# A change to a kernel

A Trainium2 kernel in Tile. Each change is traced through the code before it is run; then its result is given, and at the end why.

## The inputs

From the reference program:

~~~python
kernel_name = 'mk_macaron_d1_jaxref_r4_0ed17a'
~~~

The reference program's inputs, by name, type and shape:

~~~text
L0_attn_x: float32 [4, 1024, 512]
L0_attn_W_in: float32 [2048, 512]
L0_attn_conv_w: float32 [1024, 4]
L0_attn_conv_b: float32 [1024]
L0_attn_Wx: float32 [160, 1024]
L0_attn_dt_ln_w: float32 [128]
L0_attn_b_ln_w: float32 [16]
L0_attn_c_ln_w: float32 [16]
L0_attn_Wdt: float32 [1024, 128]
L0_attn_dt_bias: float32 [1024]
L0_attn_A: float32 [1024, 16]
L0_attn_D: float32 [1024]
L0_attn_Wout: float32 [512, 1024]
L0_ffn_gate_w: float32 [1408, 512]
L0_ffn_up_w: float32 [1408, 512]
L0_ffn_down_w: float32 [512, 1408]
L0_ffn_gate_s: float32 [1408]
L0_ffn_up_s: float32 [1408]
L0_ffn_down_s: float32 [512]
~~~

## The kernel

This version passes the check below.

~~~python
from contextlib import ExitStack
import concourse.bass as bass
import concourse.tile as tile
from concourse import mybir
from concourse.masks import make_identity
from concourse._compat import with_exitstack
F32 = mybir.dt.float32
AF = mybir.ActivationFunctionType
ALU = mybir.AluOpType
PSUM = bass.MemoryType.PSUM
P = 128
B, L, H = 4, 1024, 512
I, N, K, R = 1024, 16, 4, 128
INTER = 1408
EPS = 1e-5
KH = H // P
NI = I // P
NF = INTER // P
T = 256
J = T // P
CPB = L // T
NCS = B * CPB
Q = 32
S = P // Q
NS = N // S
BC = 2 * N
RO = R + BC
HEAD = 10
LEAD = 13
BEGUN = 7
THREE = (1, 3, 5, 8, 10, 12)
RING = 15
@with_exitstack
def macaron_kernel(ctx: ExitStack, tc: tile.TileContext, a: dict, out: bass.AP):
    nc = tc.nc
    const = ctx.enter_context(tc.tile_pool(name="const", bufs=1))
    small = ctx.enter_context(tc.tile_pool(name="small", bufs=4))
    p1 = ctx.enter_context(tc.tile_pool(name="p1", bufs=1))
    p2 = ctx.enter_context(tc.tile_pool(name="p2", bufs=2))
    p3 = ctx.enter_context(tc.tile_pool(name="p3", bufs=3))
    p4 = ctx.enter_context(tc.tile_pool(name="p4", bufs=4))
    p8 = ctx.enter_context(tc.tile_pool(name="p8", bufs=8))
    ring = ctx.enter_context(tc.tile_pool(name="ring", bufs=RING))
    dram = ctx.enter_context(tc.tile_pool(name="scratch", bufs=1, space=bass.MemoryType.DRAM))
    dram4 = ctx.enter_context(tc.tile_pool(name="scratch4", bufs=4, space=bass.MemoryType.DRAM))
    ps_a = ctx.enter_context(tc.tile_pool(name="ps_a", bufs=4, space=PSUM))
    ps_y = ctx.enter_context(tc.tile_pool(name="ps_y", bufs=1, space=PSUM))
    ps_m = ctx.enter_context(tc.tile_pool(name="ps_m", bufs=3, space=PSUM))
    yps = ps_y.tile([P, 2, T], F32, name="yps")
    ident = const.tile([P, P], F32, name="ident")
    make_identity(nc, ident)
    neg_half = const.tile([P, 4], F32, name="neg_half")
    nc.gpsimd.memset(neg_half, -0.5)
    fold = const.tile([P, Q], F32, name="fold")
    nc.vector.tensor_tensor(fold, ident[:, 0:Q], ident[:, Q : 2 * Q], ALU.add)
    for s in range(2, S):
        nc.vector.tensor_tensor(fold, fold, ident[:, s * Q : (s + 1) * Q], ALU.add)
    gate_s = const.tile([P, NF], F32, name="gate_s")
    up_s = const.tile([P, NF], F32, name="up_s")
    conv_w = const.tile([P, NI, K], F32, name="conv_w")
    conv_b = const.tile([P, NI], F32, name="conv_b")
    dt_b = const.tile([P, NI], F32, name="dt_b")
    d_w = const.tile([P, NI], F32, name="d_w")
    a_w = const.tile([P, NI * S, NS], F32, name="a_w")
    ln_w = const.tile([P, RO], F32, name="ln_w")
    ds2 = const.tile([P, H], F32, name="ds2")
    w_x = const.tile([P, NI, RO], F32, name="w_x")
    w_dt = const.tile([P, I], F32, name="w_dt")
    state = const.tile([P, NI * S, NS], F32, name="state")
    g_all = const.tile([P, NI, T], F32, name="g")
    back = const.tile([P, KH, K - 1], F32, name="back")
    def load_small():
        nc.scalar.dma_start(out=gate_s, in_=a["gate_s"])
        nc.scalar.dma_start(out=up_s, in_=a["up_s"])
        for t, n in ((conv_w, "conv_w"), (conv_b, "conv_b"), (dt_b, "dt_bias"), (d_w, "D"), (a_w, "A")):
            nc.scalar.dma_start(out=t, in_=a[n])
        for o, n, m in ((0, "dt_ln_w", R), (R, "b_ln_w", N), (R + N, "c_ln_w", N)):
            nc.scalar.dma_start(out=ln_w[:, o : o + m], in_=a[n].partition_broadcast(P))
        nc.scalar.dma_start(out=ds2, in_=a["down_s"].partition_broadcast(P))
        nc.vector.tensor_scalar(ds2, ds2, 0.5, None, ALU.mult)
    def load(**kw):
        return tc.keep_in_program_order(nc.sync.dma_start(**kw))
    def load_resident():
        load(out=w_x, in_=a["Wx"].rearrange("(k p) o -> p k o", p=P))
        load(out=w_dt, in_=a["Wdt"])
    class Work:
        def __init__(self, cost, vector, emit, blocks=(), until=None, settled=False):
            self.cost, self.vector, self.emit, self.settled = cost, vector, emit, settled
            self.blocks, self.until = blocks, until or self
    queue = []
    given, held = {}, {}
    def fetch():
        while queue and sum(map(len, held.values())) < LEAD:
            w = queue[0]
            got = given.setdefault(id(w), [])
            name, it = w.blocks[len(got)]
            t = ring.tile([P, H], F32, tag="w", name=f"w_{name}")
            load(out=t, in_=a[name][it])
            got.append(t)
            held.setdefault(id(w.until), []).append(t)
            if len(got) == len(w.blocks):
                queue.pop(0)
    stores = []
    def store(out, in_):
        stores.append([0, out, in_])
    def write(age=0):
        while stores and stores[0][0] >= age:
            _, out, in_ = stores.pop(0)
            load(out=out, in_=in_)
    pin = tc.keep_in_program_order
    deferred = []
    def defer(parts, emit):
        deferred.append([parts, emit])
    def passed(entries):
        for e in entries:
            e[0] -= 1
        while deferred and deferred[0][0] <= 0:
            deferred.pop(0)[1]()
    def settle():
        while deferred:
            deferred.pop(0)[1]()
    def do(w):
        if w.settled:
            settle()
        before = list(deferred) if w.cost else []
        if w.blocks:
            got = given.pop(id(w))
            assert len(got) == len(w.blocks)
            w.emit(got)
        else:
            w.emit()
        passed(before)
        held.pop(id(w), None)
        fetch()
        for x in stores:
            x[0] += 1
        write(2)
    NOTHING = Work(0, 0, lambda: None)
    def then(f, *args):
        return Work(0, 0, lambda: f(*args))
    def cols(t):
        return t.rearrange("p (k o) -> p k o", k=KH)
    x1 = [dram.tile([P, H], F32, name=f"x1_{r}") for r in range(B * L // P)]
    x2 = [dram.tile([P, H], F32, name=f"x2_{r}") for r in range(B * L // P)]
    def stats(src, name):
        stt = small.tile([P, nc.vector.BN_STATS_DIM], F32, tag="st", name=f"st{name}")
        mv = small.tile([P, nc.vector.BN_AGGR_DIM], F32, tag="mv", name=f"mv{name}")
        ve = small.tile([P, 1], F32, tag="ve", name=f"ve{name}")
        rs = small.tile([P, 1], F32, tag="rs", name=f"rs{name}")
        nb = small.tile([P, 1], F32, tag="nb", name=f"nb{name}")
        nc.vector.bn_stats(stt, src)
        nc.vector.bn_aggr(mv, stt)
        xn = p3.tile([P, H], F32, tag="xn", name=f"xn{name}")
        def roots():
            pin(nc.gpsimd.tensor_scalar(ve, mv[:, 1:2], EPS, None, ALU.add))
            pin(nc.gpsimd.tensor_tensor(rs, ve, neg_half[:, 0:1], ALU.pow))
            pin(nc.gpsimd.tensor_scalar(nb, mv[:, 0:1], rs, -1.0, ALU.mult, ALU.mult))
        left = [roots, lambda: pin(nc.scalar.activation(xn, src, AF.Identity, bias=nb, scale=rs))]
        def more():
            if left:
                left.pop(0)()
                defer(1, more)
        defer(1, more)
        return xn, left
    def flip(cell, dst, name, more=lambda: None):
        xn, left = cell
        while left:
            left.pop(0)()
        tp = ps_m.tile([P, KH, P], F32, tag="mm", name=f"tp{name}")
        for k in range(KH):
            nc.tensor.transpose(tp[:, k, :], xn[:, k * P : (k + 1) * P], ident)
        def out_of():
            pin(nc.scalar.copy(dst, tp))
            more()
        defer(1, out_of)
    class FFN:
        def __init__(self, name, tiles):
            self.name, self.tiles = name, tiles
            self.n = len(tiles) * P
            self.x = {}
        def load(self):
            if any(stage == 2 for stage, _ in self.tiles):
                settle()
                write()
            for t, (stage, r) in enumerate(self.tiles):
                if t in self.x:
                    continue
                x = self.x[t] = p8.tile([P, H], F32, tag="xf", name=f"xf{self.name}_{t}")
                load(out=x, in_=a["x"][r * P : (r + 1) * P, :] if stage == 1 else x2[r])
        def stats(self, t):
            return stats(self.x[t], f"f{self.name}_{t}")
        def flip(self, xn, t):
            if not hasattr(self, "xT"):
                self.xT = p1.tile([P, KH, 2 * T], F32, tag="fxT", name=f"fxT{self.name}")
            flip(xn, self.xT[:, :, t * P : (t + 1) * P], f"f{self.name}_{t}")
        def product(self, name, it, t):
            o = ps_m.tile([P, 2 * T], F32, tag="mm", name=f"{name}{self.name}_{it}")
            w = cols(t)
            for k in range(KH):
                nc.tensor.matmul(
                    o[:, : self.n], lhsT=w[:, k, :], rhs=self.xT[:, k, : self.n],
                    start=(k == 0), stop=(k == KH - 1),
                )
            return o[:, : self.n]
        def gate(self):
            self.done = 0
            def part(it):
                def emit(w):
                    if it == 0:
                        self.hd = p1.tile([P, NF, 2 * T], F32, tag="hd", name=f"hd{self.name}")
                    gp = self.product("gate_w", it, w[0])
                    nc.scalar.activation(
                        self.hd[:, it, : self.n], gp, AF.Copy, scale=gate_s[:, it : it + 1]
                    )
                    if it % 4 == 3 or it == NF - 1:
                        h = self.hd[:, self.done : it + 1, : self.n]
                        nc.scalar.activation(h, h, AF.Silu)
                        self.done = it + 1
                return Work(KH * self.n, 0, emit, [("gate_w", it)], settled=it == 0)
            return [part(it) for it in range(NF)]
        def up(self):
            def part(it):
                def emit(w):
                    up = self.product("up_w", it, w[0])
                    h = self.hd[:, it, : self.n]
                    nc.vector.scalar_tensor_tensor(h, up, up_s[:, it : it + 1], h, ALU.mult, ALU.mult)
                return Work(KH * self.n, self.n, emit, [("up_w", it)])
            return [part(it) for it in range(NF)]
        def down(self):
            wd = []
            def part(t):
                def emit(w=None):
                    wd.extend(w or [])
                    nm = f"{self.name}_{t}"
                    op = ps_m.tile([P, H], F32, tag="mm", name=f"fo{nm}")
                    for it in range(NF):
                        nc.tensor.matmul(
                            op, lhsT=self.hd[:, it, t * P : (t + 1) * P], rhs=wd[it],
                            start=(it == 0), stop=(it == NF - 1),
                        )
                    x = self.x[t]
                    tmp = p2.tile([P, H], F32, tag="tmp", name=f"tmp{nm}")
                    stage, r = self.tiles[t]
                    def scaled():
                        pin(nc.vector.tensor_tensor(tmp, op, ds2, ALU.mult))
                        defer(1, added)
                    def added():
                        pin(nc.gpsimd.tensor_tensor(x, x, tmp, ALU.add))
                        store(x1[r] if stage == 1 else out[r * P : (r + 1) * P, :], x)
                    defer(1, scaled)
                return Work(NF * H, H, emit, [("down_w", it) for it in range(NF)] if t == 0 else ())
            r = [part(t) for t in range(len(self.tiles))]
            r[0].until, r[0].settled = r[-1], True
            return r
    st = {k: {} for k in range(NCS)}
    def prep_load(k):
        settle()
        write()
        for j in range(J):
            x = st[k]["xi", j] = p4.tile([P, H], F32, tag="xi", name=f"xi{k}_{j}")
            load(out=x, in_=x1[k * J + j])
    def prep_stats(k, j):
        return stats(st[k]["xi", j], f"m{k}_{j}")
    def prep_flip(k, j, xn):
        if j == 0:
            st[k]["xnT"] = p1.tile([P, KH, K - 1 + T], F32, tag="xnT", name=f"mxT{k}")
        xnT = st[k]["xnT"]
        def edges():
            if j == 0 and k % CPB == 0:
                pin(nc.gpsimd.memset(xnT[:, :, 0 : K - 1], 0.0))
            elif j == 0:
                pin(nc.gpsimd.tensor_copy(xnT[:, :, 0 : K - 1], back))
            if j == J - 1:
                pin(nc.gpsimd.tensor_copy(back, xnT[:, :, T : T + K - 1]))
        o = K - 1 + j * P
        flip(xn, xnT[:, :, o : o + P], f"m{k}_{j}", edges)
    def prep_conv(k):
        def part(i):
            def emit(w):
                if i == 0:
                    st[k]["u"] = p2.tile([P, NI, T], F32, tag="u", name=f"u{k}")
                u = st[k]["u"]
                hp = ps_m.tile([P, 512], F32, tag="mm", name=f"hp{k}_{i}")
                w = cols(w[0])
                for kk in range(KH):
                    nc.tensor.matmul(
                        hp[:, : K - 1 + T], lhsT=w[:, kk, :], rhs=st[k]["xnT"][:, kk, :],
                        start=(kk == 0), stop=(kk == KH - 1),
                    )
                nc.scalar.activation(
                    u[:, i, :], hp[:, 0:T], AF.Identity,
                    bias=conv_b[:, i : i + 1], scale=conv_w[:, i, 0:1],
                )
                def taps():
                    for q in range(1, K):
                        pin(nc.vector.scalar_tensor_tensor(
                            u[:, i, :], hp[:, q : q + T], conv_w[:, i, q : q + 1], u[:, i, :],
                            ALU.mult, ALU.add,
                        ))
                    if i == NI - 1:
                        defer(1, lambda: pin(nc.scalar.activation(u, u, AF.Silu)))
                defer(1, taps)
            return Work(KH * T, 4 * T, emit, [("W_in", i)], settled=i == 0)
        return [part(i) for i in range(NI)]
    def prep_params(k):
        d = st[k]
        sn = [None] * J
        parts = ((0, R), (R, N), (R + N, N))
        def product(j):
            def emit():
                if j == 0:
                    d["sp"] = ps_m.tile([P, J, T], F32, tag="mm", name=f"sp{k}")
                sp = d["sp"]
                for i in range(NI):
                    nc.tensor.matmul(
                        sp[:, j, :RO], lhsT=d["u"][:, i, j * P : (j + 1) * P], rhs=w_x[:, i, :],
                        start=(i == 0), stop=(i == NI - 1),
                    )
                if j == J - 1:
                    scaled(sp)
            return Work(NI * RO, H, emit, settled=j == 0)
        def scaled(sp):
            todo = []
            for j in range(J):
                nm = f"{k}_{j}"
                sq = p1.tile([P, RO], F32, tag="sq", name=f"sq{nm}")
                ss = small.tile([P, 3], F32, tag="ss", name=f"ss{nm}")
                rr = small.tile([P, 3], F32, tag="rr", name=f"rr{nm}")
                sn[j] = p2.tile([P, RO], F32, tag="sn", name=f"sn{nm}")
                for q, (o, m) in enumerate(parts):
                    nc.scalar.activation(
                        sq[:, o : o + m], sp[:, j, o : o + m], AF.Square, accum_out=ss[:, q : q + 1]
                    )
                nc.gpsimd.tensor_scalar(ss[:, 0:1], ss[:, 0:1], 1.0 / R, EPS, ALU.mult, ALU.add)
                nc.gpsimd.tensor_scalar(ss[:, 1:3], ss[:, 1:3], 1.0 / N, EPS, ALU.mult, ALU.add)
                nc.gpsimd.tensor_tensor(rr, ss, neg_half[:, 0:3], ALU.pow)
                todo.append((j, rr))
            def weigh():
                for j, rr in todo:
                    for q, (o, m) in enumerate(parts):
                        pin(nc.vector.scalar_tensor_tensor(
                            sn[j][:, o : o + m], sp[:, j, o : o + m], rr[:, q : q + 1],
                            ln_w[:, o : o + m], ALU.mult, ALU.mult,
                        ))
            defer(1, weigh)
        def turn():
            tsT = d["tsT"] = p1.tile([P, T], F32, tag="tsT", name=f"tsT{k}")
            bcT = p1.tile([BC, T], F32, tag="bcT", name=f"bcT{k}")
            t1 = ps_m.tile([P, 2, T], F32, tag="mm", name=f"t1{k}")
            for j in range(J):
                c = slice(j * P, (j + 1) * P)
                nc.tensor.transpose(t1[:, 0, c], sn[j][:, 0:R], ident)
                nc.tensor.transpose(t1[0:BC, 1, c], sn[j][:, R:RO], ident)
            nc.vector.tensor_copy(tsT, t1[:, 0, :])
            nc.vector.tensor_copy(bcT, t1[0:BC, 1, :])
            row = dram4.tile([BC // S, S, T], F32, tag="bcd", name=f"bcd{k}")
            load(out=row.rearrange("g s t -> (g s) t"), in_=bcT)
            bc = d["bc"] = p2.tile([P, BC // S, T], F32, tag="bc", name=f"bc{k}")
            for s in range(S):
                load(
                    out=bc[s * Q : (s + 1) * Q],
                    in_=row[:, s, :].unsqueeze(0).to_broadcast([Q, BC // S, T]),
                )
            d["ready"] = True
        return [product(j) for j in range(J)] + [NOTHING, Work(2 * J * P, H, turn, settled=True)]
    def head(k, i):
        d = st[k]
        nm = f"{k}_{i}"
        dp = ps_m.tile([P, 2, T], F32, tag="mm", name=f"dp{nm}")
        z = p1.tile([P, 2, T], F32, tag="z", name=f"z{nm}")
        e = p1.tile([P, 2, T], F32, tag="e", name=f"e{nm}")
        lg = p1.tile([P, 2, T], F32, tag="lg", name=f"lg{nm}")
        dd = p2.tile([P, 2, 2, T], F32, tag="dd", name=f"dd{nm}")
        de = dd[:, :, 0, :]
        def products():
            for q in range(2):
                nc.tensor.matmul(
                    dp[:, q, :], lhsT=w_dt[:, (i + q) * P : (i + q + 1) * P], rhs=d["tsT"],
                    start=True, stop=True,
                )
        def split():
            for q in range(2):
                b = dt_b[:, i + q : i + q + 1]
                pin(nc.scalar.activation(z[:, q, :], dp[:, q, :], AF.Abs, bias=b))
                pin(nc.scalar.activation(dd[:, q, 0, :], dp[:, q, :], AF.Relu, bias=b))
        def logs():
            pin(nc.scalar.activation(z, z, AF.Exp, scale=-1.0))
            pin(nc.scalar.activation(lg, z, AF.Ln, bias=1.0))
        def correct():
            pin(nc.gpsimd.tensor_tensor(e, e, z, ALU.subtract))
            pin(nc.gpsimd.tensor_tensor(lg, lg, e, ALU.subtract))
        def complete():
            pin(nc.gpsimd.tensor_tensor(de, de, lg, ALU.add))
            pin(nc.gpsimd.tensor_tensor(dd[:, :, 1, :], de, d["u"][:, i : i + 2, :], ALU.mult))
            d["dd", i] = dd[:, 0]
            d["dd", i + 1] = dd[:, 1]
        return [
            products,
            split,
            logs,
            lambda: pin(nc.gpsimd.tensor_scalar(e, z, 1.0, 1.0, ALU.add, ALU.subtract)),
            correct,
            complete,
        ]
    def rows(k, i):
        row = st[k]["row", i] = dram4.tile([S, Q, 2 * T], F32, tag="row", name=f"row{k}_{i}")
        load(out=row.rearrange("j p t -> (j p) t"), in_=st[k]["dd", i].rearrange("p a t -> p (a t)"))
    def spread(k, i):
        rep = st[k]["rep", i] = p2.tile([P, S, 2, T], F32, tag="rep", name=f"rep{k}_{i}")
        for s in range(S):
            load(
                out=rep[s * Q : (s + 1) * Q].rearrange("p j a t -> p j (a t)"),
                in_=st[k]["row", i].rearrange("j p t -> p j t"),
            )
    def gate(k):
        def part(i):
            def emit(w):
                assert k == 0 or ("gated", i) in st[k - 1]
                gp = ps_m.tile([P, 512], F32, tag="mm", name=f"gp{k}_{i}")
                w = cols(w[0])
                for kk in range(KH):
                    nc.tensor.matmul(
                        gp[:, :T], lhsT=w[:, kk, :], rhs=st[k]["xnT"][:, kk, K - 1 :],
                        start=(kk == 0), stop=(kk == KH - 1),
                    )
                nc.scalar.copy(g_all[:, i, :], gp[:, :T])
                if i == NI - 1:
                    nc.scalar.activation(g_all, g_all, AF.Silu)
            return Work(KH * T, 0, emit, [("W_in", NI + i)])
        return [part(i) for i in range(NI)]
    def unit(k, i, g):
        d = st[k]
        rep = d["rep", i]
        first, last = k % CPB == 0, k % CPB == CPB - 1
        nm = f"{k}_{i}_{g}"
        b0 = i * S
        if g == 0:
            d["yp"] = yps[:, i % 2, :]
        yp = d["yp"]
        pr = p3.tile([P, S, T], F32, tag="pr", name=f"pr{nm}")
        for h in range(0, S, 2):
            hs = slice(h, h + 2)
            da = ps_a.tile([P, 2, T], F32, tag="da", name=f"da{nm}_{h}")
            sb = p4.tile([P, 2, T], F32, tag="sb", name=f"sb{nm}_{h}")
            for j in range(2):
                nc.scalar.activation(
                    da[:, j, :], rep[:, h + j, 0, :], AF.Exp, scale=a_w[:, b0 + h + j, g : g + 1]
                )
            nc.gpsimd.tensor_tensor(
                sb, rep[:, hs, 1, :], d["bc"][:, g : g + 1, :].to_broadcast([P, 2, T]), ALU.mult
            )
            for j in range(2):
                nc.vector.tensor_tensor_scan(
                    da[:, j, :], da[:, j, :], sb[:, j, :],
                    0.0 if first else state[:, b0 + h + j, g : g + 1], ALU.mult, ALU.add,
                )
            if not last:
                nc.scalar.copy(state[:, b0 + h : b0 + h + 2, g : g + 1], da[:, :, T - 1 : T])
            if chores:
                chores.pop(0)()
            nc.vector.tensor_tensor(
                pr[:, hs, :], da, d["bc"][:, NS + g : NS + g + 1, :].to_broadcast([P, 2, T]), ALU.mult
            )
        summed.append((k, i, g, yp, pr))
    summed = []
    def add_up():
        k, i, g, yp, pr = summed.pop(0)
        for j in range(S):
            nc.tensor.matmul(
                yp[j * Q : (j + 1) * Q, :], lhsT=fold, rhs=pr[:, j, :],
                start=(g == 0), stop=(g == NS - 1),
            )
        if g == NS - 1:
            u = st[k]["u"][:, i, :]
            nc.vector.scalar_tensor_tensor(u, u, d_w[:, i : i + 1], yp, ALU.mult, ALU.add)
    def gated(k, i):
        u = st[k]["u"][:, i, :]
        pin(nc.gpsimd.tensor_tensor(u, u, g_all[:, i, :], ALU.mult))
        st[k]["gated", i] = True
    def tail_load(k):
        for j in range(J):
            x = st[k]["xo", j] = p4.tile([P, H], F32, tag="xi", name=f"xo{k}_{j}")
            load(out=x, in_=x1[k * J + j])
    def tail(k):
        wo = []
        def part(j):
            def emit(w=None):
                wo.extend(w or [])
                assert all(("gated", i) in st[k] for i in range(NI))
                x = st[k]["xo", j]
                op = ps_m.tile([P, H], F32, tag="mm", name=f"op{k}_{j}")
                for i in range(NI):
                    nc.tensor.matmul(
                        op, lhsT=st[k]["u"][:, i, j * P : (j + 1) * P], rhs=wo[i],
                        start=(i == 0), stop=(i == NI - 1),
                    )
                nc.vector.tensor_tensor(x, x, op, ALU.add)
                if k + 1 < NCS:
                    store(x2[k * J + j], x)
            return Work(NI * H, H, emit, [("Wout", i) for i in range(NI)] if j == 0 else (), settled=j == 0)
        r = [part(j) for j in range(J)]
        r[0].until = r[-1]
        return r
    def weave(xs, by):
        r = []
        for n, w in enumerate(xs):
            r.append(w)
            r += by[n : n + 1]
        return r, by[len(xs) :]
    def flips(f, prep):
        seq = [(f, t) for t in range(len(f.tiles))] if f else []
        if prep is not None:
            seq += [(None, j) for j in range(J)]
        xn = {}
        def begin(n):
            if n < len(seq):
                of, t = seq[n]
                xn[n] = of.stats(t) if of else prep_stats(prep, t)
        def start():
            begin(0)
            begin(1)
        def part(n):
            def emit():
                of, t = seq[n]
                if of:
                    of.flip(xn[n], t)
                else:
                    prep_flip(prep, t, xn[n])
                begin(n + 2)
            return Work(KH * P, H if n + 2 < len(seq) else 0, emit)
        return [Work(0, 2 * H, start)] + [part(n) for n in range(len(seq))]
    first = [(1, r) for r in range(J, NCS * J)]
    second = [(2, r) for r in range((NCS - 1) * J)]
    beside = {}
    for k in range(NCS):
        m = 3 if k in THREE else 4
        ones = min(len(first), 4 if k == 0 else 3 if k == 1 else 2)
        twos = m - ones
        beside[k] = [first.pop(0) for _ in range(ones)] + [second.pop(0) for _ in range(twos)]
        done_1 = NCS * J - len(first)
        assert done_1 >= min(NCS, k + 3) * J
        assert all(r < (k - 1) * J for stage, r in beside[k] if stage == 2)
    last = second + [(2, r) for r in range((NCS - 1) * J, NCS * J)]
    ffn = {k: FFN(k, beside[k]) for k in range(NCS)}
    def end_load():
        for j in range(J):
            end.x[len(end.tiles) - J + j] = st[NCS - 1]["xo", j]
        end.load()
    def background(k):
        f = ffn[k]
        if k == 0:
            down, turn, params = f.down(), flips(None, 1), prep_params(1)
            ready[k] = params[-1]
            return (
                weave(gate_0[BEGUN:] + f.up(), gate(0))[0] + down[:J]
                + [then(prep_load, 1), turn[0]] + weave(down[J:], turn[1:])[0] + [then(ffn[1].load)]
                + weave(prep_conv(1), flips(ffn[1], None))[0] + [NOTHING] + params
            )
        prep = k + 1 if k + 1 < NCS else None
        gates, out_of = gate(k), tail(k - 1)
        turn = flips(None, prep) if prep is not None else []
        conv = params = []
        if prep is not None:
            conv, params = prep_conv(prep), prep_params(prep)
            ready[k] = params[-1]
        parts = [then(tail_load, k - 1)]
        if prep is not None:
            parts.append(then(prep_load, k + 1))
        parts += turn[:1]
        p = [NOTHING] * 4 + gates + turn[1:] + out_of + conv
        tiles = f.gate() + f.up()
        p = [p[n : n + 2] for n in range(0, len(p), 2)]
        p += [[NOTHING]] * 4 + [[w] for w in params]
        turn = flips(ffn[k + 1], None) if k + 1 < NCS else []
        for n, w in enumerate(tiles):
            parts.append(w)
            for q in p[n : n + 1]:
                parts += q
            if n == len(tiles) - NF and k + 1 < NCS:
                parts.append(then(ffn[k + 1].load))
            if n == len(tiles) - NF and k + 1 == NCS:
                parts.append(then(tail_load, k))
                parts.append(then(end_load))
            if n == len(tiles) - 2:
                parts += turn[:1]
        w, turn = weave(turn[1:2] + f.down(), [NOTHING] + turn[2:])
        return parts + w + turn
    ready = {}
    start = FFN("p", [(1, r) for r in range(J)])
    down, gate_0 = start.down(), ffn[0].gate()
    turn_f, turn_m = flips(ffn[0], None), flips(None, 0)
    front = flips(start, None) + start.gate() + [then(load_resident)] + start.up()
    front += [down[0], turn_f[0], down[1], then(prep_load, 0)] + turn_f[1:] + [gate_0[0], gate_0[1]]
    front += [turn_m[0], gate_0[2]] + turn_m[1:] + prep_conv(0)
    front += weave(gate_0[3:BEGUN], prep_params(0))[0]
    beside_scan = [background(k) for k in range(NCS)]
    end = FFN("e", last)
    turn = flips(end, None)
    back_end = tail(NCS - 1) + turn + end.gate() + end.up() + end.down()
    for w in front + [w for b in beside_scan for w in b] + back_end:
        if w.blocks:
            queue.append(w)
    start.load()
    load_small()
    fetch()
    ffn[0].load()
    for w in front:
        do(w)
    chores = head(0, 0)
    while chores:
        chores.pop(0)()
    for i in range(2):
        rows(0, i)
        spread(0, i)
    chores = head(0, 2)
    while chores:
        chores.pop(0)()
    units = NI * NS
    unit_t, unit_v = 3 * T // 2, S * 3 * T
    for k in range(NCS):
        more = k + 1 < NCS
        parts, n, done, vector = list(beside_scan[k]), 0, 0, 0
        total = sum(w.cost for w in parts) + units * unit_t
        total_v = sum(w.vector for w in parts) + units * unit_v
        upto = parts.index(ready[k]) + 1 if more else 0
        length = len(parts)
        def step():
            w = parts.pop(0)
            do(w)
            return w.cost, w.vector
        def ahead(tiles):
            return k + (i + tiles) // NI, (i + tiles) % NI
        for i in range(NI):
            for g in range(NS):
                unit(k, i, g)
                if i == 0 and k:
                    gated(k - 1, NI - NS + g)
                if len(summed) > 1:
                    add_up()
                n += 1
                done, vector = done + unit_t, vector + unit_v
                while parts and (
                    done * total_v < vector * total
                    or (length - len(parts)) * (units - HEAD) < upto * min(n, units - HEAD)
                ):
                    c, v = step()
                    done, vector = done + c, vector + v
                k2, i2 = ahead(2)
                if i % 2 == 0 and g == 2 and k2 < NCS:
                    assert not chores
                    rows(k2, i2)
                    rows(k2, i2 + 1)
                k2, i2 = ahead(3)
                if i % 2 == 1 and g == 1 and k2 < NCS:
                    while more and i2 == 0 and ready[k] in parts:
                        c, v = step()
                        done, vector = done + c, vector + v
                    chores += head(k2, i2)
                    chores.pop(0)()
            k2, i2 = ahead(2)
            if k2 < NCS:
                spread(k2, i2)
            if i >= 4:
                gated(k, i - 4)
        add_up()
        if not more:
            for i in range(NI - NS, NI):
                gated(k, i)
        for w in parts:
            do(w)
    for w in back_end:
        do(w)
    settle()
    write()
def _blocks(w):
    o, h = w.shape
    return w.reshape(o // P, P, h // P, P).transpose(0, 3, 2, 1)
def _columns(v):
    v = v.reshape(-1, P, *v.shape[1:])
    return v.swapaxes(0, 1)
def _scan_blocks(v):
    v = v.reshape(I // Q, Q, NS, S)
    return v.transpose(3, 1, 0, 2).reshape(P, I // Q, NS)
_LAYOUTS = {
    "x": ("L0_attn_x", lambda v: v.reshape(B * L, H)),
    "W_in": ("L0_attn_W_in", _blocks),
    "conv_w": ("L0_attn_conv_w", _columns),
    "conv_b": ("L0_attn_conv_b", _columns),
    "Wx": ("L0_attn_Wx", lambda v: v.T),
    "dt_ln_w": ("L0_attn_dt_ln_w", lambda v: v),
    "b_ln_w": ("L0_attn_b_ln_w", lambda v: v),
    "c_ln_w": ("L0_attn_c_ln_w", lambda v: v),
    "Wdt": ("L0_attn_Wdt", lambda v: v.T),
    "dt_bias": ("L0_attn_dt_bias", _columns),
    "A": ("L0_attn_A", _scan_blocks),
    "D": ("L0_attn_D", _columns),
    "Wout": ("L0_attn_Wout", lambda v: v.T.reshape(NI, P, H)),
    "gate_w": ("L0_ffn_gate_w", _blocks),
    "up_w": ("L0_ffn_up_w", _blocks),
    "down_w": ("L0_ffn_down_w", lambda v: v.T.reshape(NF, P, H)),
    "gate_s": ("L0_ffn_gate_s", _columns),
    "up_s": ("L0_ffn_up_s", _columns),
    "down_s": ("L0_ffn_down_s", lambda v: v),
}
def kernel(**inputs):
    import numpy as np
    import concourse.bacc as bacc
    from concourse.bass_utils import run_bass_kernel_spmd
    nc = bacc.Bacc("TRN2", target_bir_lowering=False, num_devices=1)
    arrays, aps = {}, {}
    for name, (given, layout) in _LAYOUTS.items():
        v = np.ascontiguousarray(layout(np.asarray(inputs[given])))
        arrays[f"in_{name}_dram"] = v
        aps[name] = nc.dram_tensor(f"in_{name}_dram", v.shape, mybir.dt.from_np(v.dtype), kind="ExternalInput").ap()
    out = nc.dram_tensor("out_0_dram", (B * L, H), F32, kind="ExternalOutput").ap()
    with tile.TileContext(nc) as tc:
        macaron_kernel(tc, aps, out)
    r = run_bass_kernel_spmd(nc, [arrays], core_ids=[0])
    return r.results[0]["out_0_dram"].reshape(B, L, H)
~~~

## The check

Each version is built for the chip and then run in the instruction-level simulator with its race detector on. The run must end, and the outputs must be finite and agree with the reference within bounds. A version can fail by a data race, a semaphore race, a deadlock, NaN or inf, wrong values, a read of memory that it has not written, or a refusal by the build. The simulator fills memory that was never written with NaN and refuses most reads of bytes that still belong to an earlier tile. Tile gives a tile its slot at its first write; tiles of one tag take their slots in the order in which the code first writes them, while other ready work may be reordered; a deadlock over slots is found when the kernel is built.

## Change 1, to the kernel above

~~~diff
--- before.py
+++ after.py
@@ -354,14 +354,17 @@
             nc.vector.tensor_copy(tsT, t1[:, 0, :])
             nc.vector.tensor_copy(bcT, t1[0:BC, 1, :])
             row = dram4.tile([BC // S, S, T], F32, tag="bcd", name=f"bcd{k}")
-            load(out=row.rearrange("g s t -> (g s) t"), in_=bcT)
             bc = d["bc"] = p2.tile([P, BC // S, T], F32, tag="bc", name=f"bc{k}")
-            for s in range(S):
-                load(
-                    out=bc[s * Q : (s + 1) * Q],
-                    in_=row[:, s, :].unsqueeze(0).to_broadcast([Q, BC // S, T]),
-                )
-            d["ready"] = True
+            def out_of():
+                load(out=row.rearrange("g s t -> (g s) t"), in_=bcT)
+            def back_in():
+                for s in range(S):
+                    load(
+                        out=bc[s * Q : (s + 1) * Q],
+                        in_=row[:, s, :].unsqueeze(0).to_broadcast([Q, BC // S, T]),
+                    )
+            defer(2, out_of)
+            defer(3, back_in)
         return [product(j) for j in range(J)] + [NOTHING, Work(2 * J * P, H, turn, settled=True)]
     def head(k, i):
         d = st[k]
@@ -398,6 +401,9 @@
             products,
             split,
             logs,
+            lambda: None,
+            lambda: None,
+            lambda: None,
             lambda: pin(nc.gpsimd.tensor_scalar(e, z, 1.0, 1.0, ALU.add, ALU.subtract)),
             correct,
             complete,
@@ -606,6 +612,7 @@
     ffn[0].load()
     for w in front:
         do(w)
+    settle()
     chores = head(0, 0)
     while chores:
         chores.pop(0)()
@@ -624,6 +631,7 @@
         total_v = sum(w.vector for w in parts) + units * unit_v
         upto = parts.index(ready[k]) + 1 if more else 0
         length = len(parts)
+        settle()
         def step():
             w = parts.pop(0)
             do(w)
~~~

### Trace

1. The diff, hunk by hunk.
- Hunk 1, `turn` of `prep_params`: the DMA `bcT` → `row` (dram4, tag "bcd") moves into `out_of`, deferred by 2. The four DMAs `row` → `bc` (p2, tag "bc", 2 slots, [128, 8, 256]) move into `back_in`, deferred by 3. `d["ready"] = True` goes.
- Hunk 2, `head`: three empty steps after `logs`, so the list grows from 6 to 9. This touches `chores`, `dd` (p2), `dp` (ps_m "mm", 3 slots), `z`, `e`, `lg` and `assert not chores`.
- Hunk 3: `settle()` after `front`.
- Hunk 4: `settle()` at the top of each chunk k.

2. Is `d["ready"]` read? The only other uses of the word are the dict `ready[k] = params[-1]`, `parts.index(ready[k])` and `ready[k] in parts`. None indexes `st[k]`, so the removal changes nothing.

3. Do nine chores drain before `assert not chores`? The list is filled at odd i, g == 1, after `unit`: `chores += head(k2, i2)`, then `chores.pop(0)()` runs `products`, leaving 8. `unit` pops once per h in `range(0, S, 2)`, which with S = 4 is 2 pops. NS = 16/4 = 4.
- (i, g=2): `split`, `logs`.
- (i, g=3): empty, empty.
- (i+1, g=0): empty, the `e` step.
- (i+1, g=1): `correct`, `complete`.
- (i+1, g=2): nothing left; the assert holds and `rows(k2, i2)` follows.

That is 8 pops for 8 steps, with two spare in unit g=2.

4. Do the indices agree? At k=0, i=1, `ahead(3)` gives (0,4), and `rows(0,4)`, `rows(0,5)` come at i=2, g=2, after `complete` set `d["dd", 4]` at i=2, g=1. At i=5 the head is (k+1,0), rows at i=6. At i=7 it is (k+1,2): `complete` falls in chunk k+1 at i=0, g=1, rows at g=2. `chores` is not rebound inside the k loop, so it carries across. For k=15, i=5 and 7 give k2=16 and no head; the last head (15,6) at i=3 completes at i=4. `spread(k2, i2)` at the end of even i follows `rows`.

5. Does the later `complete` read the wrong `u`? It reads `d["u"][:, i:i+2, :]` for channel blocks 2 and 3 ahead of the running unit. `add_up` overwrites u[:, i] only after unit (k,i,3), and `gated` later still. For (k+1,2), completed at i=0, blocks 2 and 3 are untouched, and `gated(k - 1, NI - NS + g)` writes the previous chunk's tile. The read sees the Silu output.

6. Slots of the head tiles. `dp` is released after `split`, which stays at the first pop, so "mm" pressure is unchanged. `z`, `e`, `lg` (one slot each) are last read by `complete` at (i+1, g=1); the next head first writes `z` at (i+2, g=2). `dd` has 2 slots and its reader `rows` is issued before the next head writes. No slot waits on a later instruction.

7. The deferred list is first-in first-out: `while deferred and deferred[0][0] <= 0`. `turn` is `settled=True`, so `do` settles, takes `before = []`, and the list becomes [[2,out_of],[3,back_in]]. `passed(before)` lowers nothing. `out_of` always precedes `back_in`, and Tile orders the read of `row` after its write, as for any tile of a pool.

8. Is `bc` written before its first read? The reader is `d["bc"]` in unit (k+1,0,0).
- Chunk 0: `front` ends with `weave(gate_0[3:BEGUN], prep_params(0))`, four gates with product 0, product 1, NOTHING, turn. Turn is last, and the new `settle()` issues both closures.
- Background 0: `params` ends the list, so turn(1) is the last part, forced by the `while ... ready[k] in parts` loop at i=5 at the latest. Nothing follows it, and the `settle()` at the top of k=1 issues the DMAs before `unit(1,0,0)`.
- k = 1 to 14: p has 4+8+2+2+8 = 24 items in 12 pairs, 4 NOTHING groups, then 4 params at n=16..19 of 22 tiles. Up parts n=20 and 21 follow with cost, so `out_of` fires after n=21, and `back_in` at the next costed part or at the `settled` down part. The chunk-top `settle()` is a backstop.

The read is covered on every trip.

9. What does the queue block? Entries deferred behind `back_in` are held until it fires. After turn come `turn[:1]` (`start` of the next FFN's flips, cost 0) with two `more` entries, then flips. Each consumer forces its own producer.
- `flip` runs `while left: left.pop(0)()` before transposing `xn`, and a later `more` finds `left` empty.
- `xT` is read by gate part 0, `settled=it == 0`.
- `scaled` and `added` of down are deferred after `r[0].settled` emptied the list, by which time both closures are gone.

Trace for a middle k: after n=20 the list is [[1,out_of],[2,back_in],[1,more],[1,more]]. After n=21 it counts 0,1,0,0 and `out_of` fires. The first flip runs `left` itself, `back_in` fires, and so do the `more`s. Down part 0 then settles. Up parts defer nothing, so no PSUM evacuation is held longer than one part.

10. Can the moved loads deadlock the in-order Sync queue? `bc(k+1)` takes the slot of `bc(k-1)`, whose last reader is unit (k-1,7,3), issued before chunk k began. `row` is a DRAM tile, a new one for each k. `bcT` (p1, one slot) is read by `out_of` before the next `turn` writes the next tile a chunk later. The loads queued ahead of `out_of` are `fetch`, `rows`, `spread` and stores, and each waits only on instructions already issued. For k=0→1 the last of these are `spread(1,0)` and `spread(1,1)`, which wait on the rep slots read by units (0,6) and (0,7); neither needs `bc(1)`. The waits all point backwards in program order.

11. `head(k+1,0)` needs `tsT`, still written directly in `turn` by `nc.vector.tensor_copy(tsT, ...)`, so it does not depend on the deferred DMAs.

12. The chunk-top `settle()` issues pending `scaled`/`added` earlier; `settle` loops until the list is empty, so chained defers finish. `store` entries are written by later `do` calls or by `write()` in `prep_load` and `FFN.load`. For k=15 there is no `prep_params`, and the final `settle(); write()` stands. No tile shape, pool or engine operand changed; `bcT` only lives longer in a slot that is its own tag's.

13. Weighing. No fault was found. The riskiest new access is the read of `d["bc"]` in unit (1,0,0), whose DMAs would stay unissued since turn(1) is the last part of background 0; the `settle()` after `length = len(parts)` closes it. The chore count closes with two pops to spare. The forecast is a pass, with a small residual chance of a scheduling deadlock from the pinned orders.

Verdict before the run: it passes the check (chance of passing: 90 in 100).

### Result

The version passed the check.

## Why change 1 passed

A near version read memory that it had not written, or went out of bounds:

~~~text
RuntimeError: Attempt to read data for sbuf tensor bc0_822 (id: 158) accessed memory that's uninitialized
~~~

From that version to this one:

~~~diff
--- before.py
+++ after.py
@@ -404,4 +404,5 @@
             lambda: None,
             lambda: None,
+            lambda: None,
             lambda: pin(nc.gpsimd.tensor_scalar(e, z, 1.0, 1.0, ALU.add, ALU.subtract)),
             correct,
@@ -612,4 +613,5 @@
     for w in front:
         do(w)
+    settle()
     chores = head(0, 0)
     while chores:
@@ -630,4 +632,5 @@
         upto = parts.index(ready[k]) + 1 if more else 0
         length = len(parts)
+        settle()
         def step():
             w = parts.pop(0)
~~~

The change stops issuing the DMAs that fill `bc` inside `turn` and queues them with `defer(2, out_of)` and `defer(3, back_in)`. By the code, a deferred entry is emitted only after enough parts with a cost have passed through `do`, or at a `settle()`. A read traced before any write to its tile has no writer to be ordered after.

The weakest place is chunk 0. `front` ends with `weave(gate_0[3:BEGUN], prep_params(0))`, four gates against four parts, so `turn` is last and no `do` follows it before the first unit. `head`, `rows` and `spread` never call `passed`. The next reader is `unit(0, 0, 0)`, with `d["bc"][:, g : g + 1, :]`.

The near version had neither `settle()`, so that unit was traced before `back_in`. Its message names this tile: "sbuf tensor bc0_822 ... accessed memory that's uninitialized", the `bc{k}` of k = 0. The message names no instruction; the reader is likely the GpSimd multiply into `sb`.

Here the `settle()` after `front` emits both closures. The `settle()` after `length = len(parts)` also precedes `unit(0, 0, 0)`, so either covers `bc0` (not run separately). Only the second covers `bc1`, as `params` ends `background(0)` (failure without it not run). In the kernel before the change, `turn` issued the loads directly.

On a chip. No chip run of this version is shown, and a pass in the simulator leaves that open.

The trace in hindsight. The forecast was right, and step 8 decided it: it found `turn` last in `front` and in background 0, and tied each to its `settle()`. The near run confirms the danger at `bc0`; step 13 ranked `bc1`, which no run shows.

Step 6 is false in one detail: `z` and `e` are last read by `correct`, and only `lg` by `complete`; both run in the same unit, so its conclusion stands. Step 9 holds in "Each consumer forces its own producer": the reader of `xT`, gate part 0, is `settled` and so forces any flip's `out_of` copy that is still pending. Its "no PSUM evacuation is held longer than one part" holds because `back_in` fires at the end of the first flip's `do`, before that flip's entry is due.

The counts recount correctly: 8 pops for 8 steps, 24 items in 12 pairs, `turn` at n=19. The pass settles the deadlock doubt of step 13 for this build.

To carry over. When a load is moved into a countdown queue that only later work items advance, find each place where the deferring item is last in its list, and check that a flush is issued before the first read of the loaded tile.
